# A change to a kernel

A Trainium2 kernel in Tile for eight cores. Each change is traced through the code before it is run; then its result is given, and at the end why.

## The inputs

From the reference program:

~~~python
kernel_name = 'mk_xattn_ffn_d1_seqx_r4_061976'
~~~

The reference program's inputs, by name, type and shape, before any split over the cores:

~~~text
x: bfloat16 [8, 256, 512]
ctx_2048: bfloat16 [8, 256, 512]
L0_xattn_Wq: bfloat16 [512, 512]
L0_xattn_Wk: bfloat16 [128, 512]
L0_xattn_Wv: bfloat16 [128, 512]
L0_xattn_Wfc: bfloat16 [512, 512]
L0_xattn_bfc: bfloat16 [512]
L0_ffn_gate_weight: bfloat16 [8, 512]
L0_ffn_gate_w: bfloat16 [8, 352, 512]
L0_ffn_up_w: bfloat16 [8, 352, 512]
L0_ffn_down_w: bfloat16 [8, 512, 352]
L0_ffn_sh_gate_w: bfloat16 [704, 512]
L0_ffn_sh_up_w: bfloat16 [704, 512]
L0_ffn_sh_down_w: bfloat16 [512, 704]
~~~

## The kernel

This version passes the check below. Lines that stand in the diff are not repeated here, as marked.

~~~python
from contextlib import ExitStack
import concourse.bass as bass
import concourse.tile as tile
from concourse import mybir
from concourse.libnrt import PhysicalAddress, get_dma_mask_from_physical, logical_to_physical_core_id
from concourse.masks import make_identity
from concourse.kernels.custom_comms.operand import DstId, remote_transfer
BF = mybir.dt.bfloat16
F32 = mybir.dt.float32
ALU = mybir.AluOpType
ACT = mybir.ActivationFunctionType
AX = mybir.AxisListType
ENG = mybir.EngineType
GROUPS = [list(range(8))]
ALL = ("core_a", "core_b", "hbm")
P = 128
FC = [(0, 128), (128, 128), (256, 96)]
def input_shard_spec():
    return {
        "x": (ALL, None, None),
        "ctx_2048": (ALL, None, None),
        "L0_ffn_gate_w": (ALL, None, None),
        "L0_ffn_up_w": (ALL, None, None),
        "L0_ffn_down_w": (ALL, None, None),
        "L0_ffn_sh_gate_w": (ALL, None),
        "L0_ffn_sh_up_w": (ALL, None),
        "L0_ffn_sh_down_w": (None, ALL),
    }
def _mask(arm, r):
    first = arm.logical - arm.logical % 8
    src, dst = (logical_to_physical_core_id(first + i, arm.node_id_4, trn_type="TRN2") for i in (r, 0))
    return src, dst, get_dma_mask_from_physical(src, dst)
def kernel(tc: tile.TileContext, ins: dict, outs: list) -> None:
# ... lines 34 to 50 stand in the diff
        dw = stage.tile([P, 4, 352], BF, name="dw")
# ... lines 52 to 58 stand in the diff
        nc.scalar.dma_start(out=cs[:], in_=ctx[0].rearrange("(t p) d -> p t d", p=P))
        nc.scalar.dma_start(out=wk[:], in_=ins["L0_xattn_Wk"][:, :])
        nc.sync.dma_start(out=wq[:, 0:2], in_=wqr[:, 0:2])
        nc.sync.dma_start(out=wq[:, 2:4], in_=wqr[:, 2:4])
        nc.scalar.dma_start(out=wv[:], in_=ins["L0_xattn_Wv"][:, :])
        nc.sync.dma_start(out=sg[:], in_=ins["L0_ffn_sh_gate_w"][:, :])
        nc.sync.dma_start(out=su[:], in_=ins["L0_ffn_sh_up_w"][:, :])
        nc.sync.dma_start(out=sd[:], in_=ins["L0_ffn_sh_down_w"].rearrange("(a p) f -> p a f", p=P))
        for wt, nm in ((gw, "L0_ffn_gate_w"), (uw, "L0_ffn_up_w")):
            nc.sync.dma_start(out=wt[:, 0:2, :], in_=ins[nm][0, 0:256].rearrange("(a p) d -> p a d", p=P))
        nc.sync.dma_start(out=dw[:], in_=ins["L0_ffn_down_w"][0].rearrange("(a p) f -> p a f", p=P))
        for wt, nm in ((gw, "L0_ffn_gate_w"), (uw, "L0_ffn_up_w")):
# ... lines 71 to 238 stand in the diff
                if c % 4 == 0 and half == 0:
                    ovs[i // 4] = psO.tile([P, 16, 17], F32, name="ov")
                ov = ovs[i // 4]
# ... lines 242 to 367 stand in the diff
                src_core, dst_core, mask = _mask(arm, rank)
                pa = PhysicalAddress.from_phys(dst_core)
                cc.remote_dma_fused([remote_transfer(
# ... lines 371 to 379 stand in the diff
~~~

## The check

Each version is built for the chip and then run in the instruction-level simulator with its race detector on. The run must end, and the outputs must be finite and agree with the reference within bounds. A version can fail by a data race, a semaphore race, a deadlock, NaN or inf, wrong values, a read of memory that it has not written, or a refusal by the build. The simulator fills memory that was never written with NaN and refuses most reads of bytes that still belong to an earlier tile. Tile gives a tile its slot at its first write; tiles of one tag take their slots in the order in which the code first writes them, while other ready work may be reordered; a deadlock over slots is found when the kernel is built. The race detector takes semaphore waits and drains, with what follows from them, as order. Queue order serves between TensorE's matmuls and transposes, except in the row-tile case below; on another engine it does not order a compute instruction's write after an earlier compute instruction's read, whatever the distance. It also counts as data races, when nothing orders them, two engines on one PSUM bank and 32-partition quadrant, reads included; two matmuls from different row tiles of one tiling mode into one bank and quadrant; and two Pool instructions in which different Q7 cores both read or both write the same 16 partitions, the cores being counted from each operand's start partition. A wait on an engine's compute instruction covers its earlier compute instructions. Most reads of SBUF or PSUM bytes last written under another tensor's name are refused, padding included.

## Change 1, to the kernel above

~~~diff
--- before.py
+++ after.py
@@ -34,17 +34,19 @@
     nc = tc.nc
     out = outs[0]
     x, ctx = ins["x"], ins["ctx_2048"]
+    V, S, G, T = nc.vector, nc.scalar, nc.gpsimd, nc.tensor
     with ExitStack() as es:
         big = es.enter_context(tc.sbuf_pool(name="big", bufs=1))
         work = es.enter_context(tc.sbuf_pool(name="work", bufs=2))
-        sEp = es.enter_context(tc.sbuf_pool(name="sE", bufs=4))
-        stage_cm = tc.sbuf_pool(name="stage", bufs=1)
-        stage = stage_cm.__enter__()
+        sEp = es.enter_context(tc.sbuf_pool(name="sE", bufs=6))
+        stage = es.enter_context(tc.sbuf_pool(name="stage", bufs=1))
+        st0_cm = tc.sbuf_pool(name="st0", bufs=1)
+        st0 = st0_cm.__enter__()
         xs = big.tile([P, 2, 512], BF, name="xs")
-        cs = stage.tile([P, 2, 512], BF, name="cs")
-        wk = stage.tile([P, 512], BF, name="wk")
-        wv = stage.tile([P, 512], BF, name="wv")
-        wq = stage.tile([P, 4, 512], BF, name="wq")
+        cs = st0.tile([P, 2, 512], BF, name="cs")
+        wk = st0.tile([P, 512], BF, name="wk")
+        wv = st0.tile([P, 512], BF, name="wv")
+        wq = st0.tile([P, 4, 512], BF, name="wq")
         wfc = stage.tile([P, 4, 512], BF, name="wfc")
         gw = stage.tile([P, 3, 512], BF, name="gw")
         uw = stage.tile([P, 3, 512], BF, name="uw")
@@ -52,7 +54,8 @@
         sg = stage.tile([88, 512], BF, name="sg")
         su = stage.tile([88, 512], BF, name="su")
         sd = stage.tile([P, 4, 88], BF, name="sd")
-        bfc = big.tile([1, 512], BF, name="bfc")
+        bfc = stage.tile([1, 512], BF, name="bfc")
+        bfcB = stage.tile([P, 512], BF, name="bfcB")
         rw = stage.tile([8, 512], BF, name="rw")
         wqr = ins["L0_xattn_Wq"].rearrange("(a p) d -> p a d", p=P)
         nc.sync.dma_start(out=xs[:], in_=x[0].rearrange("(t p) d -> p t d", p=P))
@@ -71,168 +74,319 @@
             nc.sync.dma_start(out=wt[:96, 2, :], in_=ins[nm][0, 256:352])
         nc.sync.dma_start(out=wfc[:], in_=ins["L0_xattn_Wfc"].rearrange("(a p) d -> p a d", p=P))
         nc.sync.dma_start(out=bfc[:], in_=ins["L0_xattn_bfc"][:].unsqueeze(0))
+        nc.sync.dma_start(out=bfcB[:], in_=ins["L0_xattn_bfc"][:].partition_broadcast(P))
         nc.sync.dma_start(out=rw[:], in_=ins["L0_ffn_gate_weight"][:, :])
         identt = big.tile([P, P], BF, name="ident")
         make_identity(nc, identt[:])
         ident = identt[:]
-        nhalf = big.tile([P, 2], F32, name="nhalf")
-        nc.gpsimd.memset(nhalf[:], -0.5)
-        ones1 = big.tile([1, P], BF, name="ones1")
-        nc.gpsimd.memset(ones1[:], 1.0)
         KB = big.tile([P, 8, 4, 256], BF, name="KB")
+        every = KB[:].rearrange("p a b c -> p (a b c)").rearrange("p (r t d) -> p r t d", r=8, t=2)
         Qaug = big.tile([P, 2, 32, 32], BF, name="Qaug")
-        selK = stage.tile([P, 8, 4, 32], BF, name="selK")
+        selK = st0.tile([P, 8, 4, 32], BF, name="selK")
         shA = stage.tile([P, 1216], BF, name="shA")
         exA = [stage.tile([P, 8 * fn + 512], BF, name=f"exA{j}") for j, (f0, fn) in enumerate(FC)]
-        nc.vector.memset(selK[:], 0.0)
-        nc.vector.memset(Qaug[:], 0.0)
-        nc.vector.memset(KB[:], 0.0)
         V1 = big.tile([P, 2, 8, 17], BF, name="V1")
-        nc.gpsimd.memset(V1[:], 1.0)
-        nc.gpsimd.memset(shA[:, 704:1216], 0.0)
-        nc.gpsimd.memset(exA[2][:, 768:1280], 0.0)
-        ident32t = big.tile([P, P], F32, name="ident32")
-        make_identity(nc, ident32t[:])
-        ident32 = ident32t[:]
-        nc.vector.tensor_copy(selK[:, :, :, 0:16], ident.rearrange("p (c d) -> p c d", c=8).unsqueeze(2).to_broadcast([P, 8, 4, 16]))
+        nhalf = big.tile([P, 2], F32, name="nhalf")
+        G.memset(selK[:], 0.0)
+        G.memset(nhalf[:], -0.5)
+        V.memset(KB[:, 0:4], 0.0)
+        V.tensor_copy(selK[:, :, :, 0:16], ident.rearrange("p (c d) -> p c d", c=8).unsqueeze(2).to_broadcast([P, 8, 4, 16]))
         biasK = big.tile([P, 1], F32, name="biasK")
-        nc.vector.tensor_reduce(out=biasK[:], in_=ident.rearrange("p (r s) -> p r s", s=32)[:, :, 16],
-                                op=ALU.add, axis=AX.X, negate=True)
-        def layernorm(src, dst_dtype, name):
-            st = work.tile([P, 2, 6], F32, name=name + "st")
-            mv = work.tile([P, 2, 2], F32, name=name + "mv")
-            ve = work.tile([P, 2], F32, name=name + "ve")
-            rs = work.tile([P, 2], F32, name=name + "rs")
-            dst = big.tile([P, 2, 512], dst_dtype, name=name + "o")
-            for t in range(2):
-                nc.vector.bn_stats(out=st[:, t, :], in_=src[:, t, :])
-                nc.vector.bn_aggr(out=mv[:, t, :], in_=st[:, t, :])
-                nc.vector.tensor_scalar_add(ve[:, t:t + 1], mv[:, t, 1:2], 1e-5)
-                nc.gpsimd.tensor_tensor(out=rs[:, t:t + 1], in0=ve[:, t:t + 1], in1=nhalf[:, t:t + 1], op=ALU.pow)
-            for t in range(2):
-                nc.vector.tensor_scalar(dst[:, t, :], src[:, t, :], mv[:, t, 0:1], rs[:, t:t + 1], ALU.subtract, ALU.mult)
-            return dst
+        V.tensor_reduce(out=biasK[:], in_=ident.rearrange("p (r s) -> p r s", s=32)[:, :, 16],
+                        op=ALU.add, axis=AX.X, negate=True)
+        G.memset(Qaug[:], 0.0)
+        ln = {}
+        def ln_stats(src, t, name):
+            st = work.tile([P, 6], F32, name=name + "st")
+            mv = work.tile([P, 2], F32, name=name + "mv")
+            ve = work.tile([P, 1], F32, name=name + "ve")
+            rs = work.tile([P, 1], F32, name=name + "rs")
+            V.bn_stats(out=st[:], in_=src)
+            V.bn_aggr(out=mv[:], in_=st[:])
+            V.tensor_scalar_add(ve[:], mv[:, 1:2], 1e-5)
+            G.tensor_tensor(out=rs[:], in0=ve[:], in1=nhalf[:, 0:1], op=ALU.pow)
+            ln[name, t] = (mv, rs)
+            return mv, rs
+        xn = st0.tile([P, 2, 512], BF, name="xn")
+        for t in range(2):
+            mv, rs = ln_stats(xs[:, t, :], t, "ln1")
+            V.tensor_scalar(xn[:, t, :], xs[:, t, :], mv[:, 0:1], rs[:], ALU.subtract, ALU.mult)
+        V.memset(KB[:, 4:8], 0.0)
+        G.memset(V1[:], 1.0)
+        G.memset(shA[:, 704:1216], 0.0)
+        G.memset(exA[2][:, 768:1280], 0.0)
+        onesm = big.tile([P, P], BF, name="onesm")
+        G.memset(onesm[:], 1.0)
+        ltri = big.tile([P, P], BF, name="ltri")
+        G.memset(ltri[:], 1.0)
+        G.affine_select(out=ltri[:], in_=ltri[:], compare_op=ALU.is_gt, fill=0.0, base=0, pattern=[[1, P]], channel_multiplier=-1)
+        iotai = st0.tile([P, P], mybir.dt.int32, name="iotai")
+        G.iota(iotai[:], [[1, P]], base=0, channel_multiplier=0)
+        iota1 = big.tile([P, P], BF, name="iota1")
+        G.tensor_scalar_add(iota1[:], iotai[:], 1.0)
+        iota8 = big.tile([P, 8], F32, name="iota8")
+        G.tensor_copy(iota8[:], iotai[:, 0:8])
+        gsb = big.tile([P, 2, 8], F32, name="gsb")
+        G.memset(gsb[:], -3e38)
         ei = [0]
-        def evac(o, i, eng=None):
+        def evac(o, i, eng=None, scale=None):
             if eng is None:
                 eng = ("v", "a")[ei[0] % 2]
                 ei[0] += 1
             if eng == "v":
-                nc.vector.tensor_copy(o, i)
+                if scale is None:
+                    V.tensor_copy(o, i)
+                else:
+                    V.tensor_scalar_mul(o, i, scale)
+            elif scale is None:
+                S.copy(o, i)
             else:
-                nc.scalar.copy(o, i)
-        xnT = big.tile([P, 4, 256], BF, name="xnT")
-        cT = stage.tile([P, 4, 256], BF, name="cT")
-        wkT = stage.tile([P, 4, P], BF, name="wkT")
-        wvT = stage.tile([P, 4, P], BF, name="wvT")
-        wqT = stage.tile([P, 4, 512], BF, name="wqT")
+                S.mul(o, i, scale)
+        xnT = st0.tile([P, 4, 256], BF, name="xnT")
+        cT = st0.tile([P, 4, 256], BF, name="cT")
+        wkT = st0.tile([P, 4, P], BF, name="wkT")
+        wvT = st0.tile([P, 4, P], BF, name="wvT")
+        wqT = st0.tile([P, 4, 512], BF, name="wqT")
+        kT = st0.tile([P, 256], BF, name="kT")
+        Kp = st0.tile([P, 8, 256], BF, name="Kp")
         wfcT = big.tile([P, 4, 512], BF, name="wfcT")
-        rwT = big.tile([P, 4, 8], F32, name="rwT")
-        kT = stage.tile([P, 256], BF, name="kT")
-        Kp = stage.tile([P, 8, 256], BF, name="Kp")
+        rwT = big.tile([P, 4, 8], BF, name="rwT")
         a_sh = big.tile([P, 8, 1216], BF, name="a_sh")
         a_ex = [big.tile([P, 8, 8 * fn + 512], BF, name=f"a_ex{j}") for j, (f0, fn) in enumerate(FC)]
+        QM0 = big.tile([P, 2, 8, 128], BF, name="QM0")
         cc_cm = tc.collective(replica_groups=GROUPS, sems=4,
-                                            shared_outs=[a_sh[:], a_ex[0][:], a_ex[1][:], a_ex[2][:]])
+                              shared_outs=[a_sh[:], a_ex[0][:], a_ex[1][:], a_ex[2][:]])
         cc = cc_cm.__enter__()
         sems = cc.sems
         def bcast(i, dst, src):
             inc = cc.remote_dma_broadcast_einops(dst, src, remote_sem=sems[i], repeat="R p f -> S p R f")
             cc.wait_inc(sems[i], inc, acquire=[dst])
-        trp = []
-        def tr4(src, dst, n_in=P, n_out=P, eng=None, pool=None):
-            pt = (pool or trp[0]).tile([P, 4, 128], BF, name="ptr")
+        def tr4(pool, src, dst, n_in=P, n_out=P, eng=None, scale=None, name="ptr"):
+            pt = pool.tile([P, 4, 128], BF, name=name)
             for k in range(4):
-                nc.tensor.transpose(pt[:n_out, k, 0:n_in], src(k), identt[:n_in, 0:n_in])
-            evac(dst, pt[:n_out, :, 0:n_in], eng)
+                T.transpose(pt[:n_out, k, 0:n_in], src(k), identt[:n_in, 0:n_in])
+            evac(dst, pt[:n_out, :, 0:n_in], eng, scale)
         def rows(w, *idx):
             return lambda k: w[idx + (slice(k * 128, (k + 1) * 128),)]
+        def qtr(pool, t, c0, n, dst, name="pq", eng="v"):
+            pt = pool.tile([P, 4, 128], BF, name=name)
+            for c in range(n):
+                T.transpose(pt[:, c, :], Qaug[:, t, 4 * (c0 + c):4 * (c0 + c) + 4, :].rearrange("p h s -> p (h s)"), ident)
+            evac(dst, pt[:, 0:n, :], eng)
         with tc.psum_pool(name="ps0", bufs=3) as ps0, tc.psum_pool(name="psj", bufs=4) as psj:
-            trp.append(ps0)
-            xn = layernorm(xs, BF, "ln1")
-            tr4(rows(wk, slice(None)), wkT[:])
+            tr4(ps0, rows(wk, slice(None)), wkT[:])
             for t in range(2):
-                tr4(rows(cs, slice(None), t), cT[:, :, t * 128:(t + 1) * 128])
+                tr4(ps0, rows(cs, slice(None), t), cT[:, :, t * 128:(t + 1) * 128])
             kps = psj.tile([P, 512], F32, name="pj")
             for k in range(4):
-                nc.tensor.matmul(kps[:, 0:256], wkT[:, k, :], cT[:, k, :], start=(k == 0), stop=(k == 3))
-            evac(kT[:], kps[:, 0:256])
+                T.matmul(kps[:, 0:256], wkT[:, k, :], cT[:, k, :], start=(k == 0), stop=(k == 3))
+            evac(kT[:], kps[:, 0:256], "v")
             for a in range(2):
-                tr4(rows(wq, slice(None), a), wqT[:, :, a * 128:(a + 1) * 128])
+                tr4(ps0, rows(wq, slice(None), a), wqT[:, :, a * 128:(a + 1) * 128])
             for i in range(4):
                 kp2 = psj.tile([P, 2, 256], F32, name="pj")
                 for j in range(2):
-                    nc.tensor.matmul(kp2[:, j, :], selK[:, 2 * i + j, :, :].rearrange("p r s -> p (r s)"), kT[:],
-                                     start=True, stop=True)
+                    T.matmul(kp2[:, j, :], selK[:, 2 * i + j, :, :].rearrange("p r s -> p (r s)"), kT[:], start=True, stop=True)
                 if i % 2:
-                    nc.vector.tensor_scalar_add(Kp[:, 2 * i:2 * i + 2, :], kp2[:], biasK[:])
+                    V.tensor_scalar_add(Kp[:, 2 * i:2 * i + 2, :], kp2[:], biasK[:])
                 else:
-                    nc.scalar.activation(Kp[:, 2 * i:2 * i + 2, :], kp2[:], ACT.Identity, bias=biasK[:])
-                if i % 2:
-                    for r in range(4):
-                        (nc.vector if r % 2 else nc.gpsimd).tensor_copy(
-                            KB[32 * r:32 * r + 32, 2 * i - 2:2 * i + 2, r, :], Kp[32 * r:32 * r + 32, 2 * i - 2:2 * i + 2, :])
-            for t in range(2):
-                tr4(rows(xn, slice(None), t), xnT[:, :, t * 128:(t + 1) * 128])
+                    S.activation(Kp[:, 2 * i:2 * i + 2, :], kp2[:], ACT.Identity, bias=biasK[:])
+                if i == 1:
+                    for t in range(2):
+                        tr4(ps0, rows(xn, slice(None), t), xnT[:, :, t * 128:(t + 1) * 128])
+            for r in range(4):
+                sl = slice(32 * r, 32 * r + 32)
+                (S.copy if r == 0 else V.tensor_copy)(KB[sl, 0:4, r, :], Kp[sl, 0:4, :])
             for a in range(2, 4):
-                tr4(rows(wq, slice(None), a), wqT[:, :, a * 128:(a + 1) * 128])
+                tr4(ps0, rows(wq, slice(None), a), wqT[:, :, a * 128:(a + 1) * 128])
             for t in range(2):
                 qps = psj.tile([P, 512], F32, name="pj")
                 for k in range(4):
-                    nc.tensor.matmul(qps[:], xnT[:, k, t * 128:(t + 1) * 128], wqT[:, k, :], start=(k == 0), stop=(k == 3))
-                evac(Qaug[:, t, :, 0:16], qps[:].rearrange("p (h d) -> p h d", d=16))
-            tr4(rows(wv, slice(None)), wvT[:])
+                    T.matmul(qps[:], xnT[:, k, t * 128:(t + 1) * 128], wqT[:, k, :], start=(k == 0), stop=(k == 3))
+                evac(Qaug[:, t, :, 0:16], qps[:].rearrange("p (h d) -> p h d", d=16), "av"[t])
+                if t == 0:
+                    qtr(ps0, 0, 0, 4, QM0[:, 0, 0:4, :], name="ptr")
+                    qtr(ps0, 0, 4, 4, QM0[:, 0, 4:8, :], name="ptr", eng="a")
+            for r in range(4):
+                sl = slice(32 * r, 32 * r + 32)
+                (S.copy if r == 0 else V.tensor_copy)(KB[sl, 4:8, r, :], Kp[sl, 4:8, :])
+            tr4(ps0, rows(wv, slice(None)), wvT[:])
             for t in range(2):
                 vps = psj.tile([P, 512], F32, name="pj")
                 for k in range(4):
-                    nc.tensor.matmul(vps[:, 0:128], cT[:, k, t * 128:(t + 1) * 128], wvT[:, k, :], start=(k == 0), stop=(k == 3))
-                evac(V1[:, t, :, 0:16], vps[:, 0:128].rearrange("p (g d) -> p g d", g=8))
-            tr4(rows(sg, slice(None)), shA[:, 0:704].rearrange("p (k f) -> p k f", k=4)[:, :, 0:88], n_in=88)
-            tr4(rows(su, slice(None)), shA[:, 0:704].rearrange("p (k f) -> p k f", k=4)[:, :, 88:176], n_in=88)
-            tr4(lambda k: sd[:, k, :], shA[:88, 704:1216].rearrange("p (k f) -> p k f", k=4), n_out=88)
+                    T.matmul(vps[:, 0:128], cT[:, k, t * 128:(t + 1) * 128], wvT[:, k, :], start=(k == 0), stop=(k == 3))
+                evac(V1[:, t, :, 0:16], vps[:, 0:128].rearrange("p (g d) -> p g d", g=8), "a")
+            shv = shA[:, 0:704].rearrange("p (k f) -> p k f", k=4)
+            tr4(ps0, rows(sg, slice(None)), shv[:, :, 0:88], n_in=88, eng="a")
+            tr4(ps0, rows(su, slice(None)), shv[:, :, 88:176], n_in=88, eng="a")
+            tr4(ps0, lambda k: sd[:, k, :], shA[:88, 704:1216].rearrange("p (k f) -> p k f", k=4), n_out=88, eng="a", scale=0.5)
             bcast(0, a_sh[:], shA[:])
+        st0_cm.__exit__(None, None, None)
+        mid = es.enter_context(tc.sbuf_pool(name="mid", bufs=1))
+        sA = es.enter_context(tc.sbuf_pool(name="sA", bufs=2))
+        att = mid.tile([P, 2, 512], BF, name="att")
+        attT = mid.tile([P, 4, 256], BF, name="attT")
+        xsT = mid.tile([P, 4, 256], BF, name="xsT")
+        xb = mid.tile([P, 2, 512], F32, name="xb")
+        x1 = mid.tile([P, 2, 512], F32, name="x1")
+        h = mid.tile([P, 2, 512], BF, name="h")
+        hT = mid.tile([P, 4, 256], BF, name="hT")
+        oh = mid.tile([P, 2, 8, P], BF, name="oh")
+        ohT = mid.tile([P, 8, 2, P], BF, name="ohT")
+        wg = mid.tile([P, 2, 4, 8], BF, name="wg")
+        wg32 = mid.tile([P, 4, 8], F32, name="wg32")
+        bfcT = mid.tile([P, 4], BF, name="bfcT")
+        L0 = mid.tile([P, 2, 8], F32, name="L0")
+        nsg = mid.tile([P, 8], F32, name="nsg")
+        wt = mid.tile([P, 2, 8], BF, name="wt")
+        Mb = mid.tile([P, 2, 8], BF, name="Mb")
+        ws = mid.tile([P, 8], F32, name="ws")
+        fin = mid.tile([P, 2, 512], BF, name="fin")
+        for t in range(2):
+            G.tensor_tensor(out=xb[:, t, :], in0=xs[:, t, :], in1=bfcB[:], op=ALU.add)
         fill = []
         for j, (f0, fn) in enumerate(FC):
             v = exA[j][:, 0:8 * fn].rearrange("p (k w f) -> p k w f", k=4, w=2)
-            fill.append(lambda pool, j=j, fn=fn, v=v: tr4(lambda k: gw[:fn, j, k * 128:(k + 1) * 128], v[:, :, 0, :], n_in=fn, eng="a", pool=pool))
-            fill.append(lambda pool, j=j, fn=fn, v=v: tr4(lambda k: uw[:fn, j, k * 128:(k + 1) * 128], v[:, :, 1, :], n_in=fn, eng="a", pool=pool))
-            def last(pool, j=j, f0=f0, fn=fn):
-                tr4(lambda k: dw[:, k, f0:f0 + fn],
-                    exA[j][:fn, 8 * fn:8 * fn + 512].rearrange("p (k f) -> p k f", k=4), n_out=fn, eng="a", pool=pool)
+            def gate(pool, j=j, fn=fn, v=v):
+                tr4(pool, lambda k: gw[:fn, j, k * 128:(k + 1) * 128], v[:, :, 0, :], n_in=fn, eng="a", name="pf")
+            def up(pool, j=j, fn=fn, v=v):
+                tr4(pool, lambda k: uw[:fn, j, k * 128:(k + 1) * 128], v[:, :, 1, :], n_in=fn, eng="v", name="pf")
+            def down(pool, j=j, f0=f0, fn=fn):
+                tr4(pool, lambda k: dw[:, k, f0:f0 + fn],
+                    exA[j][:fn, 8 * fn:8 * fn + 512].rearrange("p (k f) -> p k f", k=4), n_out=fn, eng="a", scale=0.5, name="pf")
                 bcast(1 + j, a_ex[j][:], exA[j][:])
-            fill.append(last)
-        for a in range(4):
-            fill.append(lambda pool, a=a: tr4(lambda k: wfc[:, a, k * 128:(k + 1) * 128], wfcT[:, :, a * 128:(a + 1) * 128], eng="a", pool=pool))
-        fill.append(lambda pool: tr4(lambda k: rw[:, k * 128:(k + 1) * 128], rwT[:], n_in=8, eng="a", pool=pool))
-        att = big.tile([P, 2, 512], BF, name="att")
-        attT = big.tile([P, 4, 256], BF, name="attT")
-        QM0 = big.tile([P, 2, 8, 128], BF, name="QM0")
-        QM1 = big.tile([P, 2, 8, 128], BF, name="QM1")
-        with tc.psum_pool(name="psS", bufs=3) as psS, tc.psum_pool(name="psT", bufs=2) as psT, \
+            fill += [gate, up, down]
+        def f_wfc(a):
+            return lambda pool: tr4(pool, rows(wfc, slice(None), a), wfcT[:, :, a * 128:(a + 1) * 128], eng="va"[a % 2], name="pf")
+        def f_rw(pool):
+            tr4(pool, rows(rw, slice(None)), rwT[:], n_in=8, eng="v", name="pf")
+        def f_xsT(t):
+            return lambda pool: tr4(pool, rows(xs, slice(None), t), xsT[:, :, t * 128:(t + 1) * 128], eng="av"[t], name="pf")
+        def f_bfcT(pool):
+            pt = pool.tile([P, 512], F32, name="pf")
+            for k in range(4):
+                T.matmul(pt[:, k:k + 1], bfc[0:1, k * 128:(k + 1) * 128], onesm[0:1, 0:1], start=True, stop=True)
+            evac(bfcT[:], pt[:, 0:4], "v")
+        def f_wg(pool):
+            pt = pool.tile([P, 512], F32, name="pf")
+            ptv = pt[:, 0:32].rearrange("p (i e) -> p i e", i=4)
+            for i in range(4):
+                for a in range(4):
+                    T.matmul(ptv[:, i, :], wfc[:, a, i * 128:(i + 1) * 128], rwT[:, a, :], start=(a == 0), stop=(a == 3))
+            V.tensor_copy(wg32[:], ptv)
+            V.tensor_copy(wg[:, 0], wg32[:])
+            V.tensor_tensor(out=wg[:, 1], in0=wg32[:], in1=wg[:, 0], op=ALU.subtract)
+        def f_L0(pool):
+            pt = pool.tile([P, 512], F32, name="pf")
+            for k in range(4):
+                T.matmul(pt[:, 16:24], onesm[:], rwT[:, k, :], start=(k == 0), stop=(k == 3))
+            for t in range(2):
+                for k in range(4):
+                    T.matmul(pt[:, 8 * t:8 * t + 8], xsT[:, k, t * 128:(t + 1) * 128], rwT[:, k, :], start=(k == 0), stop=False)
+                for k in range(4):
+                    T.matmul(pt[:, 8 * t:8 * t + 8], bfcT[:, k:k + 1].to_broadcast([P, P]), rwT[:, k, :], start=False, stop=(k == 3))
+            V.tensor_copy(L0[:], pt[:, 0:16].rearrange("p (t e) -> p t e", t=2))
+            V.tensor_scalar_mul(nsg[:], pt[:, 16:24], -1.0)
+        fill += [f_wfc(0), f_wfc(1), f_wfc(2), f_wfc(3), f_rw, f_bfcT, f_xsT(0), f_xsT(1), f_wg, f_L0]
+        z1s = {}
+        def m_attT(pool, t, name, eng):
+            tr4(pool, rows(att, slice(None), t), attT[:, :, t * 128:(t + 1) * 128], eng=eng, name=name)
+        def m_proj(pool, t, name):
+            pp = pool.tile([P, 512], F32, name=name)
+            for k in range(4):
+                T.matmul(pp[:], attT[:, k, t * 128:(t + 1) * 128], wfcT[:, k, :], start=(k == 0), stop=(k == 3))
+            V.tensor_tensor(out=x1[:, t, :], in0=pp[:], in1=xb[:, t, :], op=ALU.add)
+            mv, rs = ln_stats(x1[:, t, :], t, "ln2")
+            V.tensor_scalar(h[:, t, :], x1[:, t, :], mv[:, 0:1], rs[:], ALU.subtract, ALU.mult)
+        def m_logits(pool, t, name):
+            mv, rs = ln["ln2", t]
+            lg = pool.tile([P, 512], F32, name=name)
+            for k in range(4):
+                for p in range(2):
+                    T.matmul(lg[:, 0:8], attT[:, k, t * 128:(t + 1) * 128], wg[:, p, k, :],
+                             start=(k == 0 and p == 0), stop=(k == 3 and p == 1))
+            z1 = work.tile([P, 8], F32, name="z1")
+            V.tensor_tensor(out=z1[:], in0=lg[:, 0:8], in1=L0[:, t, :], op=ALU.add)
+            z = work.tile([P, 8], F32, name="z")
+            V.scalar_tensor_tensor(out=z[:], in0=nsg[:], scalar=mv[:, 0:1], in1=z1[:], op0=ALU.mult, op1=ALU.add)
+            V.tensor_reduce(out=gsb[:, t, 0:4], in_=z[:].rearrange("p (g e) -> p g e", e=2), op=ALU.max, axis=AX.X)
+            g8 = work.tile([P, 8], F32, name="g8")
+            V.max(out=g8[:], in_=gsb[:, t, :])
+            pen = work.tile([P, 4], F32, name="pen")
+            V.tensor_scalar(pen[:], gsb[:, t, 0:4], g8[:, 1:2], -1e30, ALU.is_lt, ALU.mult)
+            me = work.tile([P, 8], F32, name="me")
+            V.tensor_tensor(out=me[:].rearrange("p (g e) -> p g e", e=2), in0=z[:].rearrange("p (g e) -> p g e", e=2),
+                            in1=pen[:].unsqueeze(2).to_broadcast([P, 4, 2]), op=ALU.add)
+            M = None
+            for i in range(2):
+                m8 = work.tile([P, 8], F32, name=f"m8{i}")
+                V.max(out=m8[:], in_=me[:])
+                ix = work.tile([P, 8], mybir.dt.uint32, name=f"ix{i}")
+                V.max_index(out=ix[:], in_max=m8[:], in_values=me[:])
+                ixf = work.tile([P, 1], F32, name=f"ixf{i}")
+                V.tensor_copy(ixf[:], ix[:, 0:1])
+                if i == 0:
+                    M = work.tile([P, 8], F32, name="Ma")
+                    V.tensor_scalar(M[:], iota8[:], ixf[:], None, ALU.is_equal)
+                    me2 = work.tile([P, 8], F32, name="me2")
+                    V.scalar_tensor_tensor(out=me2[:], in0=M[:], scalar=-2e30, in1=me[:], op0=ALU.mult, op1=ALU.add)
+                    me = me2
+                else:
+                    V.scalar_tensor_tensor(out=Mb[:, t, :], in0=iota8[:], scalar=ixf[:], in1=M[:], op0=ALU.is_equal, op1=ALU.add)
+            le = work.tile([P, 8], F32, name="le")
+            V.tensor_scalar(le[:], z[:], g8[:, 0:1], rs[:], ALU.subtract, ALU.mult)
+            ex = work.tile([P, 8], F32, name="ex")
+            sm = work.tile([P, 1], F32, name="sm")
+            S.activation(ex[:], le[:], ACT.Exp, accum_out=sm[:])
+            rsm = work.tile([P, 1], F32, name="rsm")
+            V.reciprocal(rsm[:], sm[:])
+            V.scalar_tensor_tensor(out=wt[:, t, :], in0=ex[:], scalar=rsm[:], in1=Mb[:, t, :], op0=ALU.mult, op1=ALU.mult)
+        def m_rank(pool, t, name):
+            rk = pool.tile([P, 512], F32, name=name)
+            if t == 1:
+                T.matmul(rk[:, 0:8], onesm[:], Mb[:, 0, :], start=True, stop=False)
+            T.matmul(rk[:, 0:8], ltri[:], Mb[:, t, :], start=(t == 0), stop=True)
+            if t == 1:
+                for u in range(2):
+                    T.matmul(rk[:, 8:16], onesm[:], Mb[:, u, :], start=(u == 0), stop=(u == 1))
+                cnt = mid.tile([P, 8], mybir.dt.int32, name="cnt")
+                V.tensor_scalar(cnt[:], rk[:, 8:16], 1.0, 128.0, ALU.max, ALU.min)
+            else:
+                cnt = None
+            rp = work.tile([P, 8], BF, name="rp")
+            V.scalar_tensor_tensor(out=rp[:], in0=rk[:, 0:8], scalar=1.0, in1=Mb[:, t, :], op0=ALU.add, op1=ALU.mult)
+            V.tensor_tensor(out=oh[:, t], in0=iota1[:].unsqueeze(1).to_broadcast([P, 8, P]),
+                            in1=rp[:].unsqueeze(2).to_broadcast([P, 8, P]), op=ALU.is_equal)
+            return cnt
+        def m_ohT(pool, t, half, name, eng):
+            pt = pool.tile([P, 4, 128], BF, name=name)
+            for e in range(4):
+                T.transpose(pt[:, e, :], oh[:, t, 4 * half + e, :], ident)
+            evac(ohT[:, 4 * half:4 * half + 4, t, :], pt[:], eng)
+        with tc.psum_pool(name="psS", bufs=2) as psS, tc.psum_pool(name="psT", bufs=3) as psT, \
                 tc.psum_pool(name="psO", bufs=1) as psO, tc.psum_pool(name="psM", bufs=1) as psM, \
                 tc.psum_pool(name="psF", bufs=1) as psF, tc.manual_schedule(engines={ENG.PE}):
-            Es, ovs = {}, {}
-            def qtr(t, c0, n, dst):
-                pt = psM.tile([P, 8, 128], BF, name="pq")
-                for c in range(n):
-                    nc.tensor.transpose(pt[:, c, :], Qaug[:, t, 4 * (c0 + c):4 * (c0 + c) + 4, :].rearrange("p h s -> p (h s)"), ident)
-                nc.vector.tensor_copy(dst[:, t, c0:c0 + n, :], pt[:, 0:n, :])
+            Es, ovs, QM1 = {}, {}, {}
             def stA(i, half):
                 t, c = divmod(i, 8)
                 sp = psS.tile([P, 2, 256], F32, name="sp")
-                nc.tensor.matmul(sp[:].rearrange("p a b -> p (a b)"), QM0[:, t, c, :],
-                                 KB[:, c, 2 * half:2 * half + 2, :].rearrange("p a b -> p (a b)"), start=True, stop=True)
-                h = 4 * c + 2 * half
-                nc.vector.reduce_max(out=Qaug[:, t, h:h + 2, 16], in_=sp[:], axis=AX.X)
+                T.matmul(sp[:].rearrange("p a b -> p (a b)"), QM0[:, t, c, :],
+                         KB[:, c, 2 * half:2 * half + 2, :].rearrange("p a b -> p (a b)"), start=True, stop=True)
+                hd = 4 * c + 2 * half
+                V.reduce_max(out=Qaug[:, t, hd:hd + 2, 16], in_=sp[:], axis=AX.X)
+            def stB(i):
+                t, c = divmod(i, 8)
+                QM1[i] = work.tile([P, 1, 128], BF, name="QM1", bufs=4)
+                qtr(psM, t, c, 1, QM1[i][:])
             def stC(i, half):
                 t, c = divmod(i, 8)
                 st = psT.tile([P, 2, 2, 128], F32, name="st")
                 for rr in range(2):
                     for kt in range(2):
-                        nc.tensor.matmul(st[:, rr, kt, :], KB[:, c, 2 * half + rr, kt * 128:(kt + 1) * 128], QM1[:, t, c, :],
-                                         start=True, stop=True)
+                        T.matmul(st[:, rr, kt, :], KB[:, c, 2 * half + rr, kt * 128:(kt + 1) * 128], QM1[i][:, 0, :],
+                                 start=True, stop=True)
                 E = sEp.tile([P, 2, 2, 128], BF, name="E")
-                nc.scalar.activation(E[:], st[:], ACT.Exp, scale=0.25)
+                S.activation(E[:], st[:], ACT.Exp, scale=0.25)
                 Es[i, half] = E
             def stD(i, half):
                 t, c = divmod(i, 8)
@@ -242,126 +396,148 @@
                 E = Es.pop((i, half))
                 for rr in range(2):
                     for kt in range(2):
-                        nc.tensor.matmul(ov[:, 4 * (c % 4) + 2 * half + rr, :], E[:, rr, kt, :], V1[:, kt, c, :],
-                                         start=(kt == 0), stop=(kt == 1))
+                        T.matmul(ov[:, 4 * (c % 4) + 2 * half + rr, :], E[:, rr, kt, :], V1[:, kt, c, :],
+                                 start=(kt == 0), stop=(kt == 1))
                 if c % 4 == 3 and half == 1:
                     rc = work.tile([P, 16], F32, name="rc")
-                    nc.vector.reciprocal(rc[:], ov[:, :, 16])
-                    nc.vector.tensor_tensor(out=att[:, t, (c // 4) * 256:(c // 4) * 256 + 256].rearrange("p (h d) -> p h d", d=16),
-                                            in0=ov[:, :, 0:16], in1=rc[:].unsqueeze(2).to_broadcast([P, 16, 16]), op=ALU.mult)
-            qtr(0, 0, 8, QM0)
-            for i in range(16 + 4):
+                    V.reciprocal(rc[:], ov[:, :, 16])
+                    V.tensor_tensor(out=att[:, t, (c // 4) * 256:(c // 4) * 256 + 256].rearrange("p (h d) -> p h d", d=16),
+                                    in0=ov[:, :, 0:16], in1=rc[:].unsqueeze(2).to_broadcast([P, 16, 16]), op=ALU.mult)
+            late_fill = {12: [lambda p: m_attT(p, 0, "pf", "a"), lambda p: m_proj(p, 0, "pf")],
+                         13: [lambda p: m_logits(p, 0, "pf")],
+                         15: [lambda p: tr4(p, rows(h, slice(None), 0), hT[:, :, 0:128], eng="a", name="pf"),
+                              lambda p: m_rank(p, 0, "pf")],
+                         17: [lambda p: m_ohT(p, 0, 0, "pf", "v"), lambda p: m_ohT(p, 0, 1, "pf", "a")]}
+            for i in range(16 + 3):
+                todo = late_fill.get(i) or [fill.pop(0) for _ in range(2) if fill and i < 12]
                 if i < 16:
                     stA(i, 0)
                 if 0 <= i - 2 < 16:
                     stC(i - 2, 0)
                 if 0 <= i - 3 < 16:
                     stD(i - 3, 0)
+                if i in (2, 3):
+                    qtr(psM, 1, 4 * (i - 2), 4, QM0[:, 1, 4 * (i - 2):4 * (i - 2) + 4, :])
+                elif todo:
+                    todo.pop(0)(psF)
                 if i < 16:
                     stA(i, 1)
-                if i == 4:
-                    qtr(1, 0, 8, QM0)
                 if 0 <= i - 2 < 16:
                     stC(i - 2, 1)
                 if 0 <= i - 3 < 16:
                     stD(i - 3, 1)
+                for f in todo:
+                    f(psF)
                 if 0 <= i - 1 < 16:
-                    qtr((i - 1) // 8, (i - 1) % 8, 1, QM1)
-                for _ in range(2 if i < 5 else 1):
-                    if fill:
-                        fill.pop(0)(psF)
-                if i in (12, 19):
-                    t = (i - 12) // 7
-                    tr4(rows(att, slice(None), t), attT[:, :, t * 128:(t + 1) * 128], eng="a", pool=psF)
+                    stB(i - 1)
             assert not fill
         cc_cm.__exit__(None, None, None)
-        stage_cm.__exit__(None, None, None)
-        late = es.enter_context(tc.sbuf_pool(name="late", bufs=1))
-        every = late.tile([P, 8, 2, 512], BF, name="every")
-        nc.gpsimd.memset(every[:], 0.0)
-        cc = es.enter_context(tc.collective(replica_groups=GROUPS, sems=1, shared_outs=[every[:]]))
-        x1 = big.tile([P, 2, 512], F32, name="x1")
-        hT = big.tile([P, 4, 256], BF, name="hT")
-        hT32 = late.tile([P, 4, 256], F32, name="hT32")
-        wbc = late.tile([P, 8, 256], BF, name="wbc")
-        with tc.psum_pool(name="ps2", bufs=2) as ps2:
+        cc = es.enter_context(tc.collective(replica_groups=GROUPS, sems=1, shared_outs=[every]))
+        with tc.psum_pool(name="psA", bufs=1) as psA, tc.psum_pool(name="psY", bufs=2) as psY, \
+                tc.psum_pool(name="psG", bufs=1) as psG, tc.manual_schedule(engines={ENG.PE}):
+            acc = [psA.tile([P, 512], F32, name=f"acc{t}") for t in range(2)]
+            gu = [[psG.tile([P, 512], F32, name=f"gu{b}{w}") for w in range(2)] for b in range(2)]
+            started = [False, False]
+            turn = [0]
+            def silu_mul(g, u, n, fn, width, name):
+                gv, uv = (b[:fn, 0:n * width] for b in (g, u))
+                th = sA.tile([P, 512], F32, name="th")
+                S.activation(th[:fn, 0:n * width], gv, ACT.Tanh, scale=0.5)
+                sl = sA.tile([P, 512], F32, name="sl")
+                V.scalar_tensor_tensor(out=sl[:fn, 0:n * width], in0=th[:fn, 0:n * width], scalar=1.0, in1=gv, op0=ALU.add, op1=ALU.mult)
+                a = sA.tile([P, 512], BF, name="a", bufs=3)
+                V.tensor_tensor(out=a[:fn, 0:n * width], in0=uv, in1=sl[:fn, 0:n * width], op=ALU.mult)
+                return a
+            def shared_gu(t, g):
+                b = gu[turn[0] % 2]
+                turn[0] += 1
+                for r in range(4):
+                    for w in range(2):
+                        for k in range(4):
+                            c0 = k * 176 + w * 88
+                            T.matmul(b[w][:88, r * 128:(r + 1) * 128], a_sh[:, 4 * g + r, c0:c0 + 88], hT[:, k, t * 128:(t + 1) * 128],
+                                     start=(k == 0), stop=(k == 3))
+                return silu_mul(b[0], b[1], 4, 88, 128, "sh")
+            def to_acc(t, lhsT, rhs, last=False):
+                T.matmul(acc[t][:], lhsT, rhs, start=not started[t], stop=last)
+                started[t] = True
+            def shared_down(t, g, a):
+                for r in range(4):
+                    to_acc(t, a[:88, r * 128:(r + 1) * 128], a_sh[:88, 4 * g + r, 704:1216])
+            m_attT(psY, 1, "py", "v")
+            m_proj(psY, 1, "py")
+            for b in gu:
+                for w in range(2):
+                    T.matmul(b[w][:], KB[:, 0, 0, 0:128], Qaug[:, 0, 0:16, :].rearrange("p h s -> p (h s)"), start=True, stop=True)
+            a00 = shared_gu(0, 0)
+            m_logits(psY, 1, "py")
+            a01 = shared_gu(0, 1)
+            shared_down(0, 0, a00)
+            tr4(psY, rows(h, slice(None), 1), hT[:, :, 128:256], eng="a", name="py")
+            cnt = m_rank(psY, 1, "py")
+            a10 = shared_gu(1, 0)
+            shared_down(0, 1, a01)
+            _, regs = nc.values_load_multi_w_load_instructions(cnt[0:1, :], engines=[ENG.PE], min_val=1, max_val=128,
+                                                               skip_runtime_bounds_check_because="clamped to 1..128 when written")
+            sr = [T.shape_register(e) for e in range(8)]
+            for i in range(2):
+                T.move_shape(sr[4 * i:4 * i + 4], [[(1, v)] for v in regs[4 * i:4 * i + 4]])
+            def wslot():
+                pw = psY.tile([P, 512], F32, name="py")
+                for e in range(8):
+                    for t in range(2):
+                        T.matmul(pw[:, e:e + 1], oh[:, t, e, :], wt[:, t, e:e + 1], start=(t == 0), stop=(t == 1))
+                V.tensor_copy(ws[:], pw[:, 0:8])
+            def gather(e):
+                hg = psY.tile([P, 4, 128], F32, name="py")
+                for k in range(4):
+                    for t in range(2):
+                        T.matmul(hg[:, k, :].shape_from_register(sr[e]), h[:, t, k * 128:(k + 1) * 128],
+                                 oh[:, t, e, :].shape_from_register(sr[e]), start=(t == 0), stop=(t == 1))
+                hs = sA.tile([P, 4, 128], BF, name="hs", bufs=3)
+                evac(hs[:], hg[:], "a")
+                return hs
+            def expert_gu(e, hs):
+                b = gu[turn[0] % 2]
+                turn[0] += 1
+                for j, (f0, fn) in enumerate(FC):
+                    for w in range(2):
+                        for k in range(4):
+                            c0 = k * 2 * fn + w * fn
+                            T.matmul(b[w][:, j * 128:(j + 1) * 128].shape_from_register(sr[e]), a_ex[j][:, e, c0:c0 + P],
+                                     hs[:, k, :].shape_from_register(sr[e]), start=(k == 0), stop=(k == 3))
+                return silu_mul(b[0], b[1], 3, P, 128, "ex")
+            def expert_down(e, a):
+                y = psY.tile([P, 512], F32, name="py")
+                for j, (f0, fn) in enumerate(FC):
+                    T.matmul(y[:], a[:fn, j * 128:(j + 1) * 128], a_ex[j][:fn, e, 8 * fn:8 * fn + 512], start=(j == 0), stop=(j == 2))
+                ys = sA.tile([P, 512], BF, name="ys")
+                S.activation(ys[:], y[:], ACT.Copy, scale=ws[:, e:e + 1])
+                return ys
+            def scatter(e, ys):
+                for t in range(2):
+                    to_acc(t, ohT[:, e, t, :], ys[:], last=(e == 7))
+            hss, aas, yss = {}, {}, {}
+            hss[0] = gather(0)
+            a11 = shared_gu(1, 1)
+            shared_down(1, 0, a10)
+            wslot()
+            m_ohT(psY, 1, 0, "py", "v")
+            m_ohT(psY, 1, 1, "py", "v")
+            hss[1] = gather(1)
+            aas[0] = expert_gu(0, hss[0])
+            shared_down(1, 1, a11)
+            for e in range(1, 10):
+                if e + 1 < 8:
+                    hss[e + 1] = gather(e + 1)
+                if e < 8:
+                    aas[e] = expert_gu(e, hss[e])
+                if 0 <= e - 1 < 8:
+                    yss[e - 1] = expert_down(e - 1, aas[e - 1])
+                if 0 <= e - 2 < 8:
+                    scatter(e - 2, yss[e - 2])
             for t in range(2):
-                pp = ps2.tile([P, 512], F32, name="pp")
-                nc.tensor.matmul(pp[:], ones1[:], bfc[:], start=True, stop=False)
-                for k in range(4):
-                    nc.tensor.matmul(pp[:], attT[:, k, t * 128:(t + 1) * 128], wfcT[:, k, :], start=False, stop=(k == 3))
-                nc.vector.tensor_tensor(out=x1[:, t, :], in0=pp[:], in1=xs[:, t, :], op=ALU.add)
-            h = layernorm(x1, F32, "ln2")
-            for t in range(2):
-                pt = ps2.tile([P, 4, 128], F32, name="pp")
-                for k in range(4):
-                    nc.tensor.transpose(pt[:, k, :], h[:, t, k * 128:(k + 1) * 128], ident32)
-                nc.vector.tensor_copy(hT[:, :, t * 128:(t + 1) * 128], pt[:])
-                nc.scalar.copy(hT32[:, :, t * 128:(t + 1) * 128], pt[:])
-            lg = ps2.tile([P, 2, 8], F32, name="lg")
-            for t in range(2):
-                for k in range(4):
-                    nc.tensor.matmul(lg[:, t, :], hT32[:, k, t * 128:(t + 1) * 128], rwT[:, k, :], start=(k == 0), stop=(k == 3))
-            mxl = work.tile([P, 2], F32, name="mxl")
-            nc.vector.reduce_max(out=mxl[:], in_=lg[:], axis=AX.X)
-            le = work.tile([P, 2, 8], F32, name="le")
-            nc.vector.tensor_tensor(out=le[:], in0=lg[:], in1=mxl[:].unsqueeze(2).to_broadcast([P, 2, 8]), op=ALU.subtract)
-            ex = work.tile([P, 2, 8], F32, name="ex")
-            nc.scalar.activation(ex[:], le[:], ACT.Exp)
-            sm = work.tile([P, 2], F32, name="sm")
-            nc.vector.reduce_sum(out=sm[:], in_=ex[:], axis=AX.X)
-            rsm = work.tile([P, 2], F32, name="rsm")
-            nc.vector.reciprocal(rsm[:], sm[:])
-            gs = work.tile([P, 2, 8], F32, name="gs")
-            nc.gpsimd.memset(gs[:], -1.0)
-            nc.vector.reduce_max(out=gs[:, :, 0:4], in_=ex[:].rearrange("p t (g e) -> p t g e", e=2), axis=AX.X)
-            wm = work.tile([P, 2, 8], F32, name="wm")
-            for t in range(2):
-                g8 = work.tile([P, 8], F32, name="g8")
-                nc.vector.max(out=g8[:], in_=gs[:, t, :])
-                me = work.tile([P, 8], F32, name="me")
-                nc.vector.scalar_tensor_tensor(out=me[:].rearrange("p (g e) -> p g e", e=2),
-                                               in0=gs[:, t, 0:4].unsqueeze(2).to_broadcast([P, 4, 2]), scalar=g8[:, 1:2],
-                                               in1=ex[:, t, :].rearrange("p (g e) -> p g e", e=2), op0=ALU.is_ge, op1=ALU.mult)
-                m8 = work.tile([P, 8], F32, name="m8")
-                nc.vector.max(out=m8[:], in_=me[:])
-                we = work.tile([P, 8], F32, name="we")
-                nc.vector.scalar_tensor_tensor(out=we[:], in0=me[:], scalar=m8[:, 1:2], in1=me[:], op0=ALU.is_ge, op1=ALU.mult)
-                nc.vector.tensor_scalar_mul(wm[:, t, :], we[:], rsm[:, t:t + 1])
-            wmb = work.tile([P, 2, 8], BF, name="wmb")
-            nc.vector.tensor_copy(wmb[:], wm[:])
-            for e in range(8):
-                if e % 2 == 0:
-                    wb = ps2.tile([P, 2, 256], F32, name="pp")
-                for t in range(2):
-                    nc.tensor.matmul(wb[:, e % 2, t * 128:(t + 1) * 128], wmb[:, t, e:e + 1].to_broadcast([P, 128]), ident, start=True, stop=True)
-                if e % 2 == 1:
-                    evac(wbc[:, e - 1:e + 1, :], wb[:])
-        fin = late.tile([P, 2, 512], BF, name="fin")
-        with tc.psum_pool(name="psG", bufs=4) as psG, tc.psum_pool(name="psA", bufs=1) as psA, tc.sbuf_pool(name="sA", bufs=4) as sA:
-            acc = [psA.tile([P, 512], F32, name=f"acc{t}") for t in range(2)]
-            items = [(None, a_sh, r, 176, 88, 704) for r in range(8)]
-            for j, (f0, fn) in enumerate(FC):
-                items += [(r, a_ex[j], r, 2 * fn, fn, 8 * fn) for r in range(8)]
-            for n, (e, W, r, stride, fn, doff) in enumerate(items):
-                gp = psG.tile([P, 2, 256], F32, name="gp")
-                for w in range(2):
-                    for k in range(4):
-                        c0 = k * stride + w * fn
-                        nc.tensor.matmul(gp[:fn, w, :], W[:, r, c0:c0 + fn], hT[:, k, :], start=(k == 0), stop=(k == 3))
-                s = sA.tile([P, 256], BF, name="s")
-                nc.scalar.activation(s[:fn, :], gp[:fn, 0, :], ACT.Silu)
-                a = sA.tile([P, 256], BF, name="a")
-                nc.vector.tensor_tensor(out=a[:fn, :], in0=gp[:fn, 1, :], in1=s[:fn, :], op=ALU.mult)
-                if e is not None:
-                    a2 = sA.tile([P, 256], BF, name="a2")
-                    nc.vector.tensor_tensor(out=a2[:fn, :], in0=a[:fn, :], in1=wbc[:fn, e, :], op=ALU.mult)
-                    a = a2
-                for t in range(2):
-                    nc.tensor.matmul(acc[t][:], a[:fn, t * 128:(t + 1) * 128], W[:fn, r, doff:doff + 512],
-                                     start=(n == 0), stop=(n == len(items) - 1))
-            for t in range(2):
-                nc.vector.tensor_tensor(out=fin[:, t, :], in0=acc[t][:], in1=x1[:, t, :], op=ALU.add)
+                V.tensor_tensor(out=fin[:, t, :], in0=acc[t][:], in1=x1[:, t, :], op=ALU.add)
         for arm in tc.SwitchCoreId([ENG.Pool]):
             rank = arm.logical % 8
             if rank:
@@ -371,9 +547,9 @@
                     dst_ids=[DstId(rid=pa.rid, pnc=pa.pnc)], dma_engine_mask=mask,
                     remote_sem=cc.sems[0].sem, src=fin[:], dst=every[:, rank, :, :])])
             else:
-                cc.wait_entry_barrier(synchronizes=[every[:]])
+                cc.wait_entry_barrier(synchronizes=[every])
                 n_inc = sum(bin(_mask(arm, r)[2]).count("1") for r in range(1, 8))
-                cc.wait_inc(cc.sems[0], n_inc, acquire=[every[:]])
+                cc.wait_inc(cc.sems[0], n_inc, acquire=[every])
         nc.sync.dma_start(out=out[0].rearrange("(t p) d -> p t d", p=P), in_=fin[:])
         for r in range(1, 8):
             (nc.sync if r % 2 else nc.scalar).dma_start(out=out[r].rearrange("(t p) d -> p t d", p=P), in_=every[:, r, :, :])
~~~

### Trace

1. Hunks in order.
   - Pools: `sEp` 4→6; `stage` stays open to the end; new `st0` (cs, wk, wv, wq, selK, xn, transposes) is closed after the projections; new `mid` and `sA`.
   - Setup: new constants onesm, ltri, iota1, iota8, gsb, bfcB; `every` becomes a view of KB.
   - ps0/psj phase: KB copied in two halves; `QM0` for t=0 built early; `sd` scaled by 0.5.
   - Attention loop: psS 2, psT 3, psO 1, psM 1, psF 1; `QM1` a rotating work tile; fills and `late_fill` in psF; router from `wg`, `L0`, `nsg`.
   - FFN: psA (acc0, acc1), psY (tag "py", 2 slots), psG (four `gu` tiles); per-expert token counts in shape registers; gather, expert, scatter.
   - Tail: `every[:]` becomes `every`.

2. Space. Padded to 32 bytes, big is about 121600 bytes per partition: a_ex 69632, a_sh 19456, KB 16384, Qaug, wfcT and QM0 4096 each, xs 2048, the rest small. Stage is 30016, mid about 29184, sA 16384, sE 6144, work about 2816. The sum is near 206144 against about 208 KiB. Before `mid` opens, st0 adds 27648 in place of mid and sA, which is less. PSUM: 3+4 = 7, then 2+3+1+1+1 = 8, then 2+2+4 = 8 banks. All fit.

3. Is every byte of KB and Qaug written before its reads? `V.memset(KB[:, 0:4], 0.0)` and the later memset of 4:8 precede the copies `KB[sl, 0:4, r, :]` and `KB[sl, 4:8, r, :]`. Qaug is zeroed by `G.memset(Qaug[:], 0.0)`, then columns 0:16 are filled. QM0 for t=0 is made in ps0 before column 16 receives the max; t=1 is made at i=2 and 3, while stA for t=1 begins at i=8. Column 16 is zero in both, as scoring needs.

4. Fill order. `fill` holds 9+10 = 19 entries; i = 0..11 takes up to two each, so all are gone by i = 9. At i = 2, 3 the `qtr` branch runs and both entries fall to `for f in todo`. At i = 9 the comprehension takes the last one. f_wg follows f_rw; f_L0 follows f_xsT and f_bfcT. At i=12 attT for t=0 needs att t=0, complete with stD(7, 1) at i=10.

5. Accumulation groups sharing a bank. f_L0 ends columns 16:24 before it opens 0:8, then 8:16; m_rank closes 0:8 before 8:16; wslot and f_wg close each column group before the next. The Trainium skill's page on PSUM says a `first_mm` clears bits, not data, so closed groups keep their sums. Nothing is lost.

6. Router arithmetic. z is att·wg + (xs+bfc)·rw − mean·sum(rw), with `nsg` holding −sum. The weight `wg` is split into a bf16 value and its remainder. `le` is (z − g8[0])·rs, so the softmax matches; g8[1] selects two groups. tanh form: (th+1)·g·u with the down weights halved equals silu(g)·u. No disagreement shows.

7. Slot cycles on the fixed PE order. "a" has 3 slots: a00, a01, a10; a00 is consumed by shared_down(0,0) before a10. In the expert loop aas[e] is made before expert_down(e−1): two live. "ys" has 2: yss[e−1] is made, then scatter(e−2): two live. "hs" has 3, with two live. "QM1" has 4. "py" tiles are each read by V or S with no need of a later PE instruction. No cycle.

8. KB as a receive buffer. After the second `tc.collective`, the dummy matmuls read `KB[:, 0, 0, 0:128]`, flat elements 0..127, that is every[:,0]. Peers write every[:, rank] for rank 1..7, flat elements from 1024 up. So a remote write cannot meet that read, whenever readiness is signalled.

9. `gu` with runtime widths. expert_gu writes `b[w][:, j*128:(j+1)*128].shape_from_register(sr[e])`, only cnt[e] columns of each 128. silu_mul then reads `b[:fn, 0:n*width]` = 128 partitions × 384 columns, with shared_gu having written only 88 partitions. The leftovers were written under the same tiles by the dummy `T.matmul(b[w][:], ...)`, 128×512. The leftover is finite; its y rows get ws = 0 and zero ohT rows. That one closes.

10. The same question for `hg`. `hg = psY.tile([P, 4, 128], F32, name="py")` is a new tile per expert. Its only writers are `T.matmul(hg[:, k, :].shape_from_register(sr[e]), ...)`, which write cnt[e] of 128 columns for each k. The reader is `evac(hs[:], hg[:], "a")`, which takes all 4×128 columns. With 256 tokens, two experts each and eight experts, the counts average 64; they are clamped to 1..128 and sum to 512, so all eight cannot be 128 or above for typical inputs. For count 64, k=0 writes columns 0..63 and leaves 64..127 unwritten; k=1..3 likewise. No dummy matmul precedes it here.

11. What lies in those columns? For gather(0), the two py slots last served attT, proj, logits, the hT transpose and rank tiles for t=1. m_rank wrote only 16 columns and the transpose 1 KiB; the remaining bytes come from still older tiles. In every case they were last written under another tensor's name. The data would be harmless to arithmetic, since expert_gu reads only `hs[:, k, :].shape_from_register(sr[e])`, but the read itself is of bytes belonging to an earlier tile, which the check refuses. It happens on every core, at the first gather with a count under 128.

12. Remaining places. `a_ex[j][:, e, c0:c0 + P]` for j=2 reaches at most 3·192+96+128 = 800 ≤ 1280, and exA[2] from 768 is zeroed on all partitions. wt, oh and ws are written before use. a tiles are read at [:fn], written at 128 partitions. Operand types look legal: GpSimd touches SBUF only, and every matmul takes bf16 on both sides.

13. Weighing. Steps 2–9 and 12 close. Step 10 stands: the `gu` tiles are given full contents first, `hg` is not, and its evacuation ignores the register shape. The forecast is a refused read of another tile's bytes in `gather`, met ahead of any value comparison; the residual doubt is how the simulator accounts a register-shaped write.

Verdict before the run: it reads memory that it has not written, or goes out of bounds (chance of passing: 21 in 100).

### Result

The version read memory that it had not written, or went out of bounds.

~~~text
concourse.bass_interp.WorkerFailure: Worker process crashed during simulation: 2 (exit code 1), 3 (exit code 1), 4 (exit code 1), 5 (exit code 1), 6 (exit code 1), 7 (exit code 1), 8 (exit code 1)
Worker 2 raised RuntimeError: Attempt to read data for psum tensor py_1450 (id: 148) accessed memory that's potentially conflicting with
- py_1225 (line 295, id: 144)
- py_1369 (line 165, id: 146)
~~~

## Trying a fix

Steps 10 and 11 found this fault. In slot order gather(0) reuses the `m_proj` tile's bank, so `py_1225` fits that full-bank tile and `py_1369` the half-bank `tr4` tile over it. A repair must give every column that `evac` reads a write under `hg`'s name.

~~~diff
--- before.py
+++ after.py
@@ -493,6 +493,6 @@
                 for k in range(4):
                     for t in range(2):
-                        T.matmul(hg[:, k, :].shape_from_register(sr[e]), h[:, t, k * 128:(k + 1) * 128],
-                                 oh[:, t, e, :].shape_from_register(sr[e]), start=(t == 0), stop=(t == 1))
+                        T.matmul(hg[:, k, :], h[:, t, k * 128:(k + 1) * 128],
+                                 oh[:, t, e, :], start=(t == 0), stop=(t == 1))
                 hs = sA.tile([P, 4, 128], BF, name="hs", bufs=3)
                 evac(hs[:], hg[:], "a")
~~~

Each `k` now writes 128 columns, so the four groups fill all 512 that `evac` reads. Columns past an expert's count come from zero columns of `oh` and hold zero. No slot, bank or byte is added, and the expert gate and up products keep their register shapes. The remaining risk is hidden behind this fault: register-shaped writes into `gu`, the `KB` receive view, or values if an expert has more than 128 tokens. Chance of passing: 71 in 100.

The patched version passed the check.

The run confirms that full-width writes clear the refused read and that no second fault which this check reports lay behind it; the patched version was not run on a chip. The patch cures the fault and gives up the count-sized widths in `gather`, while `expert_gu` keeps them. Another place to mend is in front of the register-shaped matmuls: a matmul that fills all 512 columns of `hg`, as the dummy one does for `gu` (not run).

## Why change 1 failed

The rule is the check's own: most reads of SBUF or PSUM bytes last written under another tensor's name are refused. A register-shaped matmul counts as a write of the columns that its register gives, while the evacuation reads the whole tile.

Before the change no matmul took its width from a register: `gp[:fn, w, :]` was written over all 256 columns and read on the same `:fn` partitions.

By the code a chip would not be harmed: `expert_gu` reads only `hs[:, k, :].shape_from_register(sr[e])`, so the stale columns are copied but never used (not run).

The trace in hindsight. Step 10 decided it, setting register-width writes of `hg` against a full-width `evac`; step 11 added the owners of the stale bytes and noted that `expert_gu` never uses them. Steps 10 and 11 hold on what the verdict rests on. Two details are loose: step 10's 512 is the sum of the counts before the clamp, and step 12's "written at 128 partitions" holds for the expert `a` tiles only, since `shared_gu` passes 88 to `silu_mul` and `shared_down` reads the same 88. Step 11's "It happens on every core" is not shown in full: the message lists workers 2 to 8. The result settles step 13's doubt: a register-shaped write did not count as covering the tile. The patched version leaves the code of steps 2 to 9 as it was, and it passed.

To carry over. When matmul outputs are narrowed by a runtime shape register, compare their width with every later read of that PSUM tile; a full-width evacuation needs earlier writes under the same tile that together cover all it reads.
